# A change to a kernel

A Trainium2 kernel in Tile for eight cores. Each change is traced through the code before it is run; then its result is given, and at the end why.

## The inputs

From the reference program:

~~~python
kernel_name = 'mk_macaron_d1_jaxref_r8_d9d753'
~~~

The reference program's inputs, by name, type and shape, before any split over the cores:

~~~text
L0_attn_x: bfloat16 [32, 256, 128]
L0_attn_Wq: bfloat16 [128, 128]
L0_attn_Wk: bfloat16 [128, 128]
L0_attn_Wv: bfloat16 [128, 128]
L0_attn_Wo: bfloat16 [128, 128]
L0_attn_bo: bfloat16 [128]
L0_ffn_ln1_g: bfloat16 [128]
L0_ffn_ln1_b: bfloat16 [128]
L0_ffn_Wqkv: bfloat16 [128, 384]
L0_ffn_Wproj: bfloat16 [128, 128]
L0_ffn_ln2_g: bfloat16 [128]
L0_ffn_ln2_b: bfloat16 [128]
L0_ffn_Wgate: bfloat16 [128, 8]
L0_ffn_W1: bfloat16 [8, 128, 512]
L0_ffn_b1: bfloat16 [8, 512]
L0_ffn_W2: bfloat16 [8, 512, 128]
L0_ffn_b2: bfloat16 [8, 128]
~~~

## The kernel

This version passes the check below.

~~~python
import math
import ml_dtypes
import numpy as np
import concourse.bass as bass
from concourse import mybir
from concourse.kernels.custom_comms.mesh import tile_mesh_allgather_device
dt = mybir.dt
AF = mybir.ActivationFunctionType
ALU = mybir.AluOpType
AX = mybir.AxisListType
F32, F16, BF16 = dt.float32, dt.float16, dt.bfloat16
GROUP = [list(range(8))]
EPS = 1e-5
CAPACITY = 2048.0
def input_shard_spec():
    return {"L0_attn_x": (("core_a", "core_b", "hbm"), None, None)}
def _f32_consts():
    p = np.arange(128)
    f = (p % 64) // 8 % 4
    inv = (1.0 / 10000.0 ** (np.arange(0, 8, 2, dtype=np.float32) / np.float32(8.0))).astype(np.float32)
    ang = np.arange(256, dtype=np.float32)[None, :] * inv[f][:, None]
    cos, sin = np.cos(ang), np.sin(ang)
    sc = np.float32(1.0 / math.sqrt(8.0))
    expw = np.tile(8.0 - np.arange(8, dtype=np.float32), (128, 1))
    return np.concatenate([cos * sc, sin * sc, cos, sin, expw], axis=1).astype(np.float32)
def _bf16_consts():
    p = np.arange(128)
    ident = np.eye(128)
    tri = (p[:, None] <= p[None, :]).astype(np.float64)
    ones = np.ones((128, 128))
    return np.concatenate([ident, tri, ones], axis=1).astype(ml_dtypes.bfloat16)
BIG = 60000.0
def _f16_consts():
    sel = np.zeros((128, 4, 2, 64))
    for hp in range(2):
        sel[48 + hp, :, hp, :] = 1.0
    r = np.arange(64)
    sel[64:, :, :] = BIG * np.eye(64)[:, None, None, :]
    tq = np.zeros((128, 64))
    tk = np.zeros((128, 64))
    tq[64:] = -BIG * (r[None, :] < r[:, None])
    tk[64:] = -BIG * (r[None, :] > r[:, None])
    return np.concatenate([sel.reshape(128, 512), tq, tk], axis=1).astype(np.float16)
def kernel(tc, ins, outs):
    nc = tc.nc
    V, S, G, T = nc.vector, nc.scalar, nc.gpsimd, nc.tensor
    out = outs[0]
    PS = bass.MemoryType.PSUM
    cf_d = nc.inline_tensor(_f32_consts(), name="cf32")
    cb_d = nc.inline_tensor(_bf16_consts(), name="cbf16")
    rk_d = nc.inline_tensor(
        np.repeat((np.arange(8)[None, :] < np.arange(8)[:, None]).astype(np.float32), 8, axis=1), name="rkmask"
    )
    ch_d = nc.inline_tensor(_f16_consts(), name="cf16")
    with (
        tc.manual_schedule(engines={mybir.EngineType.PE, mybir.EngineType.Activation, mybir.EngineType.DVE}),
        tc.tile_pool(name="const", bufs=1) as cp,
        tc.tile_pool(name="state", bufs=1) as sp,
        tc.tile_pool(name="work", bufs=2) as wp,
        tc.tile_pool(name="small", bufs=3) as mp,
        tc.tile_pool(name="psm", bufs=2, space=PS) as psm,
        tc.tile_pool(name="pst", bufs=3, space=PS) as pst,
        tc.tile_pool(name="psx", bufs=2, space=PS) as psx,
        tc.tile_pool(name="pso", bufs=1, space=PS) as pso,
    ):
        cb = cp.tile([128, 128 * 3], BF16, name="cb")
        nc.scalar.dma_start(out=cb[:], in_=cb_d[:, :])
        xin = [cp.tile([128, 4, 128], BF16, name=f"xin{j}") for j in range(2)]
        xd = ins["L0_attn_x"][:, :, :].rearrange("b (q p) d -> p (b q) d", p=128)
        nc.sync.dma_start(out=xin[0][:], in_=xd[:, 0:4, :])
        rows = cp.tile([36, 128], BF16, name="rows")
        for i, k in enumerate(["L0_ffn_ln1_g", "L0_ffn_ln1_b", "L0_ffn_ln2_g", "L0_ffn_ln2_b"]):
            nc.sync.dma_start(out=rows[32 + i : 33 + i, :], in_=ins[k][:].rearrange("(o d) -> o d", o=1))
        nc.sync.dma_start(out=rows[0:32, :], in_=ins["L0_ffn_b1"][:, :].rearrange("e (c f) -> (e c) f", f=128))
        wqkv = cp.tile([128, 384], BF16, name="wqkv")
        nc.scalar.dma_start(out=wqkv[:], in_=ins["L0_ffn_Wqkv"][:, :])
        ch = cp.tile([128, 640], F16, name="ch")
        nc.scalar.dma_start(out=ch[:], in_=ch_d[:, :])
        cf = cp.tile([128, 1024 + 8], F32, name="cf")
        nc.scalar.dma_start(out=cf[:], in_=cf_d[:, :])
        nc.sync.dma_start(out=xin[1][:], in_=xd[:, 4:8, :])
        wproj = cp.tile([128, 128], BF16, name="wproj")
        nc.sync.dma_start(out=wproj[:], in_=ins["L0_ffn_Wproj"][:, :])
        wg = cp.tile([128, 8], BF16, name="wg")
        nc.sync.dma_start(out=wg[:], in_=ins["L0_ffn_Wgate"][:, :])
        bo = cp.tile([1, 128], BF16, name="bo")
        wa = cp.tile([128, 4, 128], BF16, name="wa")
        b2 = cp.tile([32, 4, 128], BF16, name="b2")
        rkm = cp.tile([128, 64], F32, name="rkm")
        w1 = cp.tile([128, 8, 512], BF16, name="w1")
        w2 = cp.tile([128, 8, 4, 128], BF16, name="w2")
        def load_rest():
            for e in range(0, 8, 2):
                nc.sync.dma_start(
                    out=w1[:, e : e + 2, :], in_=ins["L0_ffn_W1"][e : e + 2, :, :].rearrange("e d f -> d e f")
                )
                nc.sync.dma_start(
                    out=w2[:, e : e + 2, :, :],
                    in_=ins["L0_ffn_W2"][e : e + 2, :, :].rearrange("e (c f) d -> f e c d", f=128),
                )
                yield
            G.memset(b2[:], 0.0)
            for t in range(4):
                nc.sync.dma_start(out=b2[8 * t : 8 * t + 8, t, :], in_=ins["L0_ffn_b2"][:, :])
            yield
            pid = nc.sync.partition_id()
            nc.sync.dma_start(out=rkm[:], in_=rk_d[bass.ds(pid, 1), :].to_broadcast([128, 64]))
            yield
            for i, k in enumerate(["L0_attn_Wq", "L0_attn_Wk", "L0_attn_Wv", "L0_attn_Wo"]):
                nc.sync.dma_start(out=wa[:, i, :], in_=ins[k][:, :])
            nc.sync.dma_start(out=bo[:], in_=ins["L0_attn_bo"][:].rearrange("(o d) -> o d", o=1))
            yield
            for j in range(2):
                for hp in range(2):
                    G.tensor_copy(
                        perm(wap[:, j, :])[:, hp, :, :],
                        wa[:, j, :].rearrange("p (c h i) -> p h i c", h=2, i=8)[:, hp, :, :],
                    )
        tabs = (cf[:, 0:512], cf[:, 512:1024])
        expw = cf[:, 1024:1032]
        idb = cb[:, 0:128]
        trib = cb[:, 128:256]
        oneb = cb[:, 256:384]
        qd = [cp.tile([128, 2, 8, 256], F16, name=f"qd{j}") for j in range(3)]
        kz = [cp.tile([128, 8, 4, 2, 64], F16, name=f"kz{j}") for j in range(3)]
        kd = [cp.tile([128, 2, 8, 256], F16, name=f"kd{j}") for j in range(3)]
        qz = [cp.tile([128, 8, 4, 2, 64], F16, name=f"qz{j}") for j in range(3)]
        zsel = ch[:, 0:512].rearrange("p (o c) -> p o c", o=1).to_broadcast([128, 8, 512])
        def clear_copy(d):
            G.memset(d[:, 1, :, :].rearrange("p a t -> p (a t)").bitcast(F32), 0.0)
        def set_mask(eng, d, c0):
            m = ch[:, c0 : c0 + 64].rearrange("p (o c) -> p o c", o=1).to_broadcast([128, 32, 64])
            eng(d[:, 0, :, :].rearrange("p a (b t) -> p (a b) t", t=64), m)
        def set_select(eng, d):
            eng(d[:].rearrange("p a b h t -> p (a b h t)").rearrange("p (u c) -> p u c", c=512), zsel)
        nhalf = cp.tile([128, 8], F32, name="nhalf")
        V.memset(nhalf[:], -0.5)
        euler = cp.tile([128, 32], F32, name="euler")
        V.memset(euler[:], math.e)
        for d in (kd[0], kd[1]):
            clear_copy(d)
        id16 = cp.tile([128, 128], F16, name="id16")
        V.tensor_copy(id16[:], idb)
        id32 = cp.tile([128, 128], F32, name="id32")
        V.tensor_copy(id32[:], idb)
        scr = [nc.dram_tensor(f"scr{i}", [2, 2, 3, 8, 8, 256], F16) for i in range(12)]
        mscr = [nc.dram_tensor(f"mscr{i}", [2, 8, 4, 64], F16) for i in range(12)]
        vz = [cp.tile([128, 2, 4, 8, 18], F16, name=f"vz{j}") for j in range(2)]
        prob = [cp.tile([128, 6 * 512], F16, name=f"prob{i}") for i in range(2)]
        cols = cp.tile([128, 36], F32, name="cols")
        b1c = cols[:, 0:32].rearrange("p (e c) -> p e c", e=8)
        g1c, be1c, g2c, be2c = (cols[:, 32 + i : 33 + i] for i in range(4))
        perm = lambda a: a.rearrange("p (h i c) -> p h i c", h=2, i=8)
        wqr = cp.tile([128, 4, 128], BF16, name="wqr")
        wvf = cp.tile([128, 128], BF16, name="wvf")
        wap = cp.tile([128, 2, 128], BF16, name="wap")
        wv5 = wqkv[:].rearrange("p (c h s i) -> p s h i c", h=2, s=3, i=8)
        def prepare():
            set_mask(V.tensor_copy, kd[0], 576)
            yield
            prow = psm.tile([128, 36], BF16, tag="m", name="prow")
            T.transpose(prow[:], rows[:], idb[0:36, 0:36])
            V.tensor_copy(cols[:], prow[:])
            yield
            for j in (1, 0):
                r = perm(wqr[:, 2 * j + 1, :])
                for hp in range(2):
                    V.tensor_copy(perm(wqr[:, 2 * j, :])[:, hp, :, :], wv5[:, j, hp, :, :])
                    V.tensor_scalar(
                        out=r[:, hp, 0:4, :], in0=wv5[:, j, hp, 4:8, :], scalar1=-1.0, scalar2=None, op0=ALU.mult
                    )
                    V.tensor_copy(r[:, hp, 4:8, :], wv5[:, j, hp, 0:4, :])
            yield
            set_select(V.tensor_copy, qz[0])
            yield
            V.tensor_copy(
                wvf[:].rearrange("p (h i) -> p h i", i=8),
                wqkv[:].rearrange("p (h s i) -> p h s i", s=3, i=8)[:, :, 2, :],
            )
            for j in range(2):
                G.memset(vz[j][:].rearrange("p a b c d -> p (a b c d)").bitcast(F32), 0.0)
                for hp in range(2):
                    G.memset(vz[j][64 * hp : 64 * hp + 64, :, :, :, 9 * hp + 8 : 9 * hp + 9], 1.0)
            yield
            clear_copy(qd[0])
            set_mask(V.tensor_copy, qd[0], 512)
            yield
            set_select(V.tensor_copy, kz[0])
            yield
            set_mask(V.tensor_copy, kd[1], 576)
            yield
            set_select(V.tensor_copy, qz[1])
            clear_copy(qd[1])
            yield
            set_mask(V.tensor_copy, qd[1], 512)
            yield
            set_select(S.copy, kz[1])
            clear_copy(kd[2])
            yield
            set_mask(G.tensor_copy, kd[2], 576)
            set_select(S.copy, qz[2])
            yield
            clear_copy(qd[2])
            set_mask(G.tensor_copy, qd[2], 512)
            set_select(S.copy, kz[2])
            for t_ in prob:
                G.memset(t_[:, 2048:3072].bitcast(F32), 0.0)
            yield
        x = [sp.tile([128, 4, 128], F32, name=f"x{j}") for j in range(2)]
        xn = [sp.tile([128, 4, 128], F32, name=f"xn{j}") for j in range(2)]
        h2 = [sp.tile([128, 512], F16, name=f"h2_{j}") for j in range(2)]
        h2lo = [sp.tile([128, 512], F16, name=f"h2lo_{j}") for j in range(2)]
        saved = sp.tile([128, 8, 4, 128], F16, name="saved")
        clock, pending, beside = [0], [], []
        def later(n, fn):
            pending.append((clock[0] + n, fn))
        def slot():
            clock[0] += 1
            due = [e_ for e_ in pending if e_[0] <= clock[0]]
            for e_ in due:
                pending.remove(e_)
            for e_ in due:
                e_[1]()
            for g_ in list(beside):
                if next(g_, beside) is beside:
                    beside.remove(g_)
        def run(main):
            for _ in main:
                slot()
        def drain():
            while pending or beside:
                slot()
        def chain(*gens):
            for g_ in gens:
                yield from g_
        order = mybir.DependencyInfo(mybir.DependencyClass.NoSync, mybir.DependencyReason.DATA)
        def act(kind, *args, **kw):
            S.activation(*args, **kw)
        def stats(src, double):
            st = mp.tile([128, 2, 6], F32, tag="bst", name="bst")
            mv = mp.tile([128, 2, 2], F32, tag="mv", name="mv")
            for t in range(2):
                V.bn_stats(st[:, t, :], src[:, t, :])
                V.bn_aggr(mv[:, t, :], st[:, t, :])
            ve = mp.tile([128, 2, 2], F32, tag="ve", name="ve")
            V.tensor_scalar(out=ve[:, 0, :], in0=mv[:, :, 1], scalar1=EPS, scalar2=None, op0=ALU.add)
            if double:
                V.tensor_scalar(
                    out=ve[:, 1, :], in0=mv[:, :, 1], scalar1=1.0 + EPS, scalar2=EPS * EPS, op0=ALU.mult, op1=ALU.add
                )
            n = 2 if double else 1
            r = mp.tile([128, 2, 2], F32, tag="r", name="r")
            G.tensor_tensor(
                out=r[:, 0:n, :], in0=ve[:, 0:n, :], in1=nhalf[:, 0 : 2 * n].rearrange("p (a t) -> p a t", t=2), op=ALU.pow
            )
            return mv, r
        def normalize(dst, src, mv, r):
            nm = mp.tile([128, 2], F32, tag="nmr", name="nmr")
            V.scalar_tensor_tensor(out=nm[:], in0=mv[:, :, 0], scalar=-1.0, in1=r, op0=ALU.mult, op1=ALU.mult)
            for t in range(2):
                S.activation(dst[:, t, :], src[:, t, :], AF.Identity, bias=nm[:, t : t + 1], scale=r[:, t : t + 1])
        def turned(src):
            p = psm.tile([128, 256], F32, tag="m", name="ptr")
            for t in range(2):
                T.transpose(p[:, 128 * t : 128 * t + 128], src[:, t, :], id32[:])
            return p
        def affine(p, gcol, bcol):
            d32 = wp.tile([128, 256], F32, tag="d32", name="d32")
            if gcol is not None:
                S.activation(d32[:], p[:], AF.Identity, bias=bcol, scale=gcol)
            else:
                S.copy(d32[:], p[:])
            return d32
        def split(hi, lo, d32):
            V.tensor_copy(hi, d32[:])
            G.tensor_tensor(out=lo, in0=d32[:], in1=hi, op=ALU.subtract)
        LOAD, TURN = 13, 8
        SC = 1.0 / math.sqrt(8.0)
        flat = lambda a: a.rearrange("p (o f) -> p o f", o=1)
        max_done, score_done = {-3, -2, -1}, {-3, -2, -1}
        def front(A, b, fast=False):
            ly, rope = A["ly"], A["rope"]
            idx = 4 * ly + b
            j, bb = divmod(b, 2)
            while not A["ready"][b]:
                yield
            src = A["src"][j][:, 2 * bb : 2 * bb + 2, :]
            mv, r = stats(src, rope)
            yield
            yield
            xh = wp.tile([128, 2, 128], F32, tag="xh", name="xh")
            normalize(xh, src, mv, r[:, 1 if rope else 0, :])
            if rope:
                for t in range(2):
                    G.tensor_scalar(
                        out=xn[j][:, 2 * bb + t, :], in0=src[:, t, :], scalar1=mv[:, t, 0:1], scalar2=r[:, 0, t : t + 1],
                        op0=ALU.subtract, op1=ALU.mult,
                    )
            yield
            p = turned(xh)
            yield
            d32 = affine(p, g1c if rope else None, be1c)
            yield
            h16 = wp.tile([128, 256], F16, tag="h16", name="h16")
            hlo = wp.tile([128, 256], F16, tag="hlo", name="hlo")
            split(h16[:], hlo[:], d32)
            hdup = wp.tile([128, 4, 2, 64], F16, tag="hdup", name="hdup")
            G.tensor_copy(hdup[:], h16[:].rearrange("p (b o k) -> p b o k", b=4, o=1).to_broadcast([128, 4, 2, 64]))
            yield
            yield
            hl = wp.tile([128, 2, 3, 256], F16, tag="hl", name="hl")
            sd = scr[idx]
            def store(w):
                (V if fast else G).tensor_copy(hl[:, w, 2 if w else 1, :], hl[:, w, 0, :])
                for hp in range(2):
                    nc.sync.dma_start(
                        out=sd[w, hp, :, :, :, :].rearrange("s i c t -> (i c) s t"), in_=hl[64 * hp : 64 * hp + 64, w, :, :]
                    )
            if rope:
                for w in (1, 0):
                    p = psm.tile([128, 2, 256], F32, tag="m", name="pq")
                    for i in range(2):
                        T.matmul(p[:, i, :], wqr[:, 2 * w + i, :], h16[:], start=i == 0, stop=False)
                    for i in range(2):
                        T.matmul(p[:, i, :], wqr[:, 2 * w + i, :], hlo[:], start=False, stop=i == 1)
                    yield
                    t1 = wp.tile([128, 2, 256], F32, tag="t1", name="t1")
                    t3 = wp.tile([128, 256], F32, tag="t3", name="t3")
                    V.tensor_tensor(out=t1[:], in0=p[:], in1=tabs[w].rearrange("p (a t) -> p a t", a=2), op=ALU.mult)
                    (V if fast else G).tensor_tensor(out=t3[:], in0=t1[:, 0, :], in1=t1[:, 1, :], op=ALU.add)
                    if not fast:
                        yield
                    V.tensor_copy(hl[:, w, 0, :], t3[:])
                    (V if fast else G).tensor_tensor(
                        out=hl[:, w, 1 if w else 2, :], in0=t3[:], in1=hl[:, w, 0, :], op=ALU.subtract
                    )
                    store(w)
            else:
                p = psm.tile([128, 2, 256], F32, tag="m", name="pq")
                for i in range(2):
                    T.matmul(p[:, i, :], wap[:, i, :], h16[:], start=i == 0, stop=False)
                for i in range(2):
                    T.matmul(p[:, i, :], wap[:, i, :], hlo[:], start=False, stop=i == 1)
                yield
                for w in (1, 0):
                    f = 1.0 if w else SC
                    S.mul(hl[:, w, 0, :], p[:, w, :], f)
                    V.scalar_tensor_tensor(
                        out=hl[:, w, 1 if w else 2, :], in0=p[:, w, :], scalar=f, in1=hl[:, w, 0, :],
                        op0=ALU.mult, op1=ALU.subtract,
                    )
                    store(w)
            A["stored"].add(b)
            yield
            pv = psm.tile([128, 4, 128], F32, tag="m", name="pv")
            for kb in range(4):
                T.matmul(
                    pv[:, kb, :], hdup[:, kb, :, :].rearrange("p o k -> p (o k)"), wvf[:] if rope else wa[:, 2, :],
                    start=kb == 0, stop=kb == 3,
                )
            yield
            for hp in range(2):
                ps = slice(64 * hp, 64 * hp + 64)
                S.copy(
                    vz[j][ps, bb, :, :, 9 * hp : 9 * hp + 8],
                    pv[ps, :, :].rearrange("p k (c h i) -> p k c h i", h=2, i=8)[:, :, :, hp, :],
                )
        def load_maxima(A, b):
            idx = 4 * A["ly"] + b
            while b not in A["stored"] or idx - 3 not in max_done:
                yield
            n, sd = idx % 3, scr[idx]
            for hp in range(2):
                nc.sync.dma_start(
                    out=kd[n][8 * hp : 8 * hp + 8, :, :, :].rearrange("p c a t -> p c (a t)"),
                    in_=flat(sd[1, hp, 0, :, :, :].rearrange("i c t -> i (c t)")).to_broadcast([8, 2, 2048]),
                )
                nc.sync.dma_start(
                    out=qz[n][8 * hp : 8 * hp + 8, :, :, hp, :],
                    in_=sd[0, hp, 0, :, :, :].rearrange("i c (b t) -> i c b t", b=4),
                )
            A["loaded"][b] = clock[0]
        def load_scores(A, b):
            idx = 4 * A["ly"] + b
            while b not in A["loaded"] or idx - 3 not in score_done:
                yield
            n, sd = idx % 3, scr[idx]
            nc.sync.dma_start(
                out=qd[n][0:48, :, :, :].rearrange("p c a t -> p c (a t)"),
                in_=flat(sd[0, :, :, :, :, :].rearrange("h s i c t -> (h s i) (c t)")).to_broadcast([48, 2, 2048]),
            )
            for hp in range(2):
                nc.sync.dma_start(
                    out=kz[n][24 * hp : 24 * hp + 24, :, :, hp, :],
                    in_=sd[1, hp, :, :, :, :].rearrange("s i c (b t) -> (s i) c b t", b=4),
                )
            A["front"][b] = clock[0]
        def since(A, key, b, n):
            return b in A[key] and clock[0] >= A[key][b] + n
        def maxima(A, b):
            while not since(A, "loaded", b, LOAD) or 4 * A["ly"] + b - 3 not in score_done:
                yield
            for n in range(10):
                max_bank(A, b, n)
                yield
        raws = {}
        def max_bank(A, b, n):
            ly = A["ly"]
            m_ = (4 * ly + b) % 3
            gg, p = divmod(n, 5)
            if n == 0:
                raws[b] = mp.tile([128, 2, 5, 8], F32, tag="raw", name="raw")
            raw = raws[b]
            mx = psx.tile([128, 512], F32, tag="mx", name="mx")
            jobs = [(p, 3, 0), (p, 2, 256), (p, 0, 448)] if p < 4 else [(c, 1, 128 * c) for c in range(4)]
            for x_, (c, i, o) in enumerate(jobs):
                c += 4 * gg
                lw = qz[m_][:, c, i, :, :].rearrange("p h t -> p (h t)")
                if i:
                    T.matmul(
                        mx[:, o : o + 64 * i], lw, kd[m_][:, 1, c, 0 : 64 * i], start=x_ == 0, stop=False
                    )
                t0 = 64 * i
                T.matmul(
                    mx[:, o + 64 * i : o + 64 * i + 64], lw, kd[m_][:, 0, c, t0 : t0 + 64],
                    start=False, stop=x_ == len(jobs) - 1,
                )
            V.tensor_reduce(
                out=raw[:, gg, p, :], in_=mx[:].rearrange("p (s k) -> p s k", k=64), axis=AX.X, op=ALU.max, negate=True
            )
            if n == 9:
                nm = mp.tile([128, 2, 4, 4], F16, tag="nm", name="nm")
                G.tensor_copy(nm[:, :, :, 0], raw[:, :, 0:4, 7])
                V.tensor_reduce(out=nm[:, :, :, 3], in_=raw[:, :, 0:4, 0:4], axis=AX.X, op=ALU.min)
                V.tensor_reduce(out=nm[:, :, :, 2], in_=raw[:, :, 0:4, 4:7], axis=AX.X, op=ALU.min)
                V.tensor_reduce(
                    out=nm[:, :, :, 1], in_=raw[:, :, 4, :].rearrange("p g (c s) -> p g c s", s=2), axis=AX.X, op=ALU.min
                )
                ms = mscr[4 * ly + b]
                def turn():
                    pn = psm.tile([32, 128], F16, tag="m", name="pn")
                    T.transpose(pn[:], nm[:].rearrange("p g c i -> p (g c i)"), id16[:])
                    nmT = mp.tile([32, 128], F16, tag="nmT", name="nmT")
                    S.copy(nmT[:], pn[:])
                    nc.sync.dma_start(
                        out=ms[:, :, :, :].rearrange("h c i q -> (c i) h q"), in_=nmT[:].rearrange("p (h q) -> p h q", h=2)
                    )
                    nc.sync.dma_start(
                        out=qd[m_][48:50, :, :, :].rearrange("p c a t -> p c (a t)"),
                        in_=flat(ms[:, :, :, :].rearrange("h c i q -> h (c i q)")).to_broadcast([2, 2, 2048]),
                    )
                    A["maxed"][b] = clock[0]
                    max_done.add(4 * ly + b)
                later(1, turn)
        def score_bank(A, b, gg, p, pr):
            m_ = (4 * A["ly"] + b) % 3
            st = pst.tile([128, 512], F32, tag="st", name="st")
            if p < 4:
                jobs = [(p, 0, 0, 1, 0), (p, 0, 1, 3, 64), (p, 1, 2, 2, 256), (p, 2, 2, 1, 384), (p, 2, 3, 1, 448)]
            else:
                jobs = [(c, kb, kb, 1, 128 * c + 32 * (kb - 1)) for c in range(4) for kb in (1, 3)]
            for x_, (c, kb, qb, n, o) in enumerate(jobs):
                c += 4 * gg
                t0 = 64 * qb
                T.matmul(
                    st[:, o : o + 64 * n], kz[m_][:, c, kb, :, :].rearrange("p h t -> p (h t)"),
                    qd[m_][:, 0 if kb == qb else 1, c, t0 : t0 + 64 * n], start=x_ == 0, stop=x_ == len(jobs) - 1,
                )
            if p < 4:
                act("exp", pr[:, 512 * p : 512 * p + 512], st[:], AF.Exp)
            else:
                zp = pr[:, 2048:3072].rearrange("p (s z q) -> p s z q", z=2, q=64)
                act("exp", zp[:, :, 1, :], st[:].rearrange("p (s q) -> p s q", q=64), AF.Exp)
        def pv_pair(b, gg, p, pr, po):
            j, bb = divmod(b, 2)
            c = 4 * gg + p
            o, z = 512 * p, 2048 + 256 * p
            first = c == 0
            for qt, kb, o_ in (
                (0, 0, o), (0, 1, z), (1, 0, o + 128), (1, 1, o + 256), (1, 2, o + 384), (1, 3, z + 128),
            ):
                T.matmul(
                    po[:, qt, c, :], pr[:, o_ : o_ + 128], vz[j][:, bb, kb, c, :], start=first, stop=c == 7 and kb == 3,
                )
                first = False
        def weigh(b, po, wo, bias, emit):
            po4 = po[:].rearrange("p a c (h i) -> p a (c h) i", h=2)
            rl = mp.tile([128, 2, 16, 1], F32, tag="rl", name="rl")
            V.reciprocal(rl[:], po4[:, :, :, 8:9])
            on = wp.tile([128, 2, 16, 8], F16, tag="on", name="on")
            V.tensor_tensor(out=on[:], in0=po4[:, :, :, 0:8], in1=rl[:].to_broadcast([128, 2, 16, 8]), op=ALU.mult)
            def turn():
                pt = psm.tile([128, 256], F16, tag="m", name="pt")
                for qb in range(2):
                    T.transpose(pt[:, 128 * qb : 128 * qb + 128], on[:, qb, :, :].rearrange("p h i -> p (h i)"), id16[:])
                oT = wp.tile([128, 256], F16, tag="oT", name="oT")
                S.copy(oT[:], pt[:])
                def out_():
                    py = psm.tile([128, 2, 128], F32, tag="m", name="py")
                    for qb in range(2):
                        T.matmul(py[:, qb, :], oT[:, 128 * qb : 128 * qb + 128], wo, start=qb == 0, stop=qb == 1 and bias is None)
                    if bias is not None:
                        T.matmul(
                            py[:], oneb[0:1, :], bias.rearrange("p (o d) -> p o d", o=1).to_broadcast([1, 2, 128]),
                            start=False, stop=True,
                        )
                    emit(b, py)
                later(2, out_)
            later(2, turn)
        def scores(A, seqs, prev=None):
            po = A.get("po")
            for u in range(2 * seqs[0], 2 * seqs[-1] + 2):
                b, gg = divmod(u, 2)
                while not since(A, "front", b, LOAD) or not since(A, "maxed", b, TURN):
                    yield
                pr = prob[u % 2]
                for p in range(5):
                    score_bank(A, b, gg, p, pr)
                    if gg == 1 and p == 4:
                        score_done.add(4 * A["ly"] + b)
                    weigh_step(A, p)
                    yield
                A["prev"] = (b, gg, pr)
        def scores_end(A):
            for p in range(4):
                weigh_step(A, p)
                yield
        def weigh_step(A, p):
            if A.get("prev") is None or p == 4:
                return
            b, gg, pr = A["prev"]
            if gg == 0 and p == 0:
                A["po"] = pso.tile([128, 2, 8, 18], F32, tag="po", name="po")
            pv_pair(b, gg, p, pr, A["po"])
            if p == 3:
                A["prev"] = None
                if gg == 1:
                    weigh(b, A["po"], A["wo"], A["bias"], A["emit"])
        def tl(tag, dtype=F32):
            return mp.tile([128, 4, 8], dtype, tag=tag, name=tag)
        bc = lambda a: a.rearrange("p (t o) -> p t o", o=1).to_broadcast([128, 4, 8])
        ew = expw.rearrange("p (o e) -> p o e", o=1).to_broadcast([128, 4, 8])
        def onehot(src, mxv, tag):
            w = tl(tag + "w")
            V.tensor_tensor(out=w[:], in0=src, in1=bc(mxv), op=ALU.is_equal)
            V.tensor_tensor(out=w[:], in0=w[:], in1=ew, op=ALU.mult)
            wm = mp.tile([128, 4], F32, tag=tag + "m", name=tag + "m")
            V.tensor_reduce(out=wm[:], in_=w[:], axis=AX.X, op=ALU.max)
            oh = tl(tag + "o")
            V.tensor_tensor(out=oh[:], in0=w[:], in1=bc(wm[:]), op=ALU.is_equal)
            return oh
        def route(j, pg, chosen, done):
            lg = tl("lg")
            V.tensor_copy(lg[:], pg[:])
            mx1 = mp.tile([128, 4], F32, tag="mx1", name="mx1")
            V.tensor_reduce(out=mx1[:], in_=lg[:], axis=AX.X, op=ALU.max)
            ex = tl("ex")
            V.tensor_tensor(out=ex[:], in0=lg[:], in1=bc(mx1[:]), op=ALU.subtract)
            ee = tl("ee")
            if j == 0:
                S.activation(ee[:], ex[:], AF.Exp)
            oh1 = onehot(lg[:], mx1[:], "o1")
            l2 = tl("l2")
            V.scalar_tensor_tensor(out=l2[:], in0=oh1[:], scalar=-3e38, in1=lg[:], op0=ALU.mult, op1=ALU.add)
            mx2 = mp.tile([128, 4], F32, tag="mx2", name="mx2")
            V.tensor_reduce(out=mx2[:], in_=l2[:], axis=AX.X, op=ALU.max)
            oh2 = onehot(l2[:], mx2[:], "o2")
            mkb = mp.tile([128, 4, 8], BF16, tag=f"mkb{j}", name="mkb")
            V.tensor_tensor(out=mkb[:], in0=oh1[:], in1=oh2[:], op=ALU.add)
            chosen(mkb)
            def gates():
                sm = mp.tile([128, 4], F32, tag="sm", name="sm")
                V.tensor_reduce(out=sm[:], in_=ee[:], axis=AX.X, op=ALU.add)
                rs_ = mp.tile([128, 4], F32, tag="rs_", name="rs_")
                V.reciprocal(rs_[:], sm[:])
                ge = mp.tile([128, 4, 8], F32, tag=f"ge{j}", name="ge")
                V.tensor_tensor(out=ge[:], in0=ee[:], in1=bc(rs_[:]), op=ALU.mult)
                V.tensor_tensor(out=ge[:], in0=ge[:], in1=mkb[:], op=ALU.mult)
                done(ge)
            def power():
                G.tensor_tensor(out=ee[:], in0=euler[:].rearrange("p (t e) -> p t e", t=4), in1=ex[:], op=ALU.pow)
                later(11, gates)
            later(*((3, power) if j else (1, gates)))
        def ffn(ly, finish, ready, src):
            A = {
                "ly": ly, "rope": True, "wo": wproj[:], "bias": None, "ready": ready, "src": src,
                "stored": set(), "loaded": {}, "front": {}, "maxed": {},
            }
            ge, mkb, kept = {}, {}, {}
            def emit(b, py):
                j, bb = divmod(b, 2)
                xs = xn[j][:, 2 * bb : 2 * bb + 2, :]
                cs = slice(256 * bb, 256 * bb + 256)
                V.tensor_tensor(out=xs, in0=xs, in1=py[:], op=ALU.add)
                mv, r = stats(xs, False)
                box = {}
                def s1():
                    box["xh"] = wp.tile([128, 2, 128], F32, tag="xh", name="xh")
                    normalize(box["xh"], xs, mv, r[:, 0, :])
                def s2():
                    box["p"] = turned(box["xh"])
                def s3():
                    box["d"] = affine(box["p"], g2c, be2c)
                def s4():
                    split(h2[j][:, cs], h2lo[j][:, cs], box["d"])
                    if bb == 1:
                        A["h2"].add(j)
                def s5():
                    pg = psm.tile([128, 4, 8], F32, tag="m", name="pg")
                    for t in range(4):
                        ts_ = slice(128 * t, 128 * t + 128)
                        T.matmul(pg[:, t, :], h2[j][:, ts_], wg[:], start=t == 0, stop=False)
                    for t in range(4):
                        ts_ = slice(128 * t, 128 * t + 128)
                        T.matmul(pg[:, t, :], h2lo[j][:, ts_], wg[:], start=False, stop=t == 3)
                    later(1, lambda: route(j, pg, lambda m_: mkb.update({j: m_}), lambda g_: ge.update({j: g_})))
                for n, fn in ((2, s1), (3, s2), (4, s3), (5, s4)):
                    later(n, fn)
                if bb == 1:
                    later(7, s5)
            A["emit"], A["h2"] = emit, set()
            def settle():
                while len(mkb) < 2:
                    yield
                tot = psm.tile([128, 8], F32, tag="m", name="tot")
                for t in range(8):
                    T.matmul(tot[:], oneb, mkb[t // 4][:, t % 4, :], start=t == 0, stop=t == 7)
                mine = mp.tile([128, 8], F32, tag="mine", name="mine")
                V.tensor_copy(mine[:], tot[:])
                every = mp.tile([128, 8, 8], F32, tag="every", name="every")
                tile_mesh_allgather_device(tc, every[:], mine[:], "R p f -> S p R f", replica_groups=GROUP)
                yield
                pcs = []
                for j in range(2):
                    pc = psm.tile([128, 4, 8], F32, tag="m", name="pc")
                    T.matmul(pc[:], trib, mkb[j][:], start=True, stop=False)
                    for d in range(1, 4):
                        T.matmul(pc[:, d:4, :], oneb, mkb[j][:, 0 : 4 - d, :], start=False, stop=j == 0 and d == 3)
                    if j:
                        for t in range(4):
                            T.matmul(
                                pc[:], oneb, mkb[0][:, t : t + 1, :].to_broadcast([128, 4, 8]), start=False, stop=t == 3
                            )
                    cn = mp.tile([128, 4, 8], F32, tag=f"cn{j}", name="cn")
                    V.tensor_copy(cn[:], pc[:])
                    pcs.append(cn)
                    yield
                for _ in range(16):
                    yield
                while len(ge) < 2:
                    yield
                wev = mp.tile([128, 8, 8], F32, tag="wev", name="wev")
                V.tensor_tensor(out=wev[:], in0=every[:], in1=rkm[:].rearrange("p (r e) -> p r e", r=8), op=ALU.mult)
                off = mp.tile([128, 8], F32, tag="off", name="off")
                V.tensor_reduce(out=off[:], in_=wev[:].rearrange("p r e -> p e r"), axis=AX.X, op=ALU.add)
                lim = mp.tile([128, 1, 8], F32, tag="lim", name="lim")
                V.tensor_scalar(out=lim[:, 0, :], in0=off[:], scalar1=-1.0, scalar2=CAPACITY, op0=ALU.mult, op1=ALU.add)
                keep = {}
                for j in (1, 0):
                    keep[j] = tl(f"keep{j}")
                    V.tensor_tensor(out=keep[j][:], in0=pcs[j][:], in1=lim[:].to_broadcast([128, 4, 8]), op=ALU.is_le)
                    gk = mp.tile([128, 4, 8], F32, tag=f"gk{j}", name="gk")
                    V.tensor_tensor(out=gk[:], in0=ge[j][:], in1=keep[j][:], op=ALU.mult)
                    kept[j] = gk
                yield
                kp = mp.tile([128, 4, 8], F16, tag="kp", name="kp")
                V.tensor_copy(kp[:], keep[0][:])
                for j in (1, 0):
                    pgt = psm.tile([32, 128], F32, tag="m", name="pgt")
                    T.transpose(pgt[:], kept[j][:].rearrange("p t e -> p (t e)"), id32[:])
                    geT = mp.tile([32, 128], F16, tag=f"geT{j}", name="geT")
                    V.tensor_copy(geT[:], pgt[:])
                    yield
                    if j == 0:
                        while A["saved"] < 8:
                            yield
                        for e in range(0, 8, 2):
                            V.tensor_tensor(
                                out=saved[:, e : e + 2, :, :], in0=saved[:, e : e + 2, :, :],
                                in1=kp[:, :, e : e + 2].rearrange("p t (e o) -> p e t o", o=1).to_broadcast([128, 2, 4, 128]),
                                op=ALU.mult,
                            )
                            yield
                    pb2 = psm.tile([128, 4, 128], F32, tag="m", name="pb2")
                    T.matmul(pb2[:], geT[:], b2[:], start=True, stop=j == 1)
                    if j == 0:
                        for e in range(8):
                            T.matmul(pb2[:], id16[:], saved[:, e, :, :], start=False, stop=e == 7)
                        yield
                    V.tensor_tensor(out=xn[j][:], in0=xn[j][:], in1=pb2[:], op=ALU.add)
                    yield
                finish(0)
            A["settle"], A["saved"] = settle, 0
            def moe():
                units = [(j, e) for j in range(2) for e in range(8)]
                pe = None
                for i in range(17):
                    if i < 16:
                        j, e = units[i]
                        while j not in A["h2"]:
                            yield
                        hm = prob[i % 2][:, 0:2048].rearrange("p (c t) -> p c t", c=4)
                    if i:
                        pj, pe_ = units[i - 1]
                        phm = prob[(i - 1) % 2][:, 0:2048].rearrange("p (c t) -> p c t", c=4)
                        while pj not in (ge if pj == 0 else kept):
                            yield
                        pe = psx.tile([128, 4, 128], F32, tag="mx", name="pe")
                    for c in range(4):
                        if i < 16:
                            ph = pst.tile([128, 512], F32, tag="st", name="ph")
                            T.matmul(ph[:], w1[:, e, 128 * c : 128 * c + 128], h2[j][:], start=True, stop=True)
                            S.activation(hm[:, c, :], ph[:], AF.Gelu, bias=b1c[:, e, c : c + 1])
                        if i:
                            for f in range(4):
                                T.matmul(
                                    pe[:, c, :], phm[:, f, 128 * c : 128 * c + 128], w2[:, pe_, f, :],
                                    start=c == 0 and f == 0, stop=c == 3 and f == 3,
                                )
                            if c == 3 and pj == 0:
                                V.tensor_tensor(
                                    out=saved[:, pe_, :, :], in0=pe[:],
                                    in1=ge[0][:, :, pe_ : pe_ + 1].to_broadcast([128, 4, 128]), op=ALU.mult,
                                )
                                A["saved"] += 1
                            elif c == 3:
                                for t in range(4):
                                    V.scalar_tensor_tensor(
                                        out=xn[1][:, t, :], in0=pe[:, t, :], scalar=kept[1][:, t, pe_ : pe_ + 1],
                                        in1=xn[1][:, t, :], op0=ALU.mult, op1=ALU.add,
                                    )
                        yield
                finish(1)
            A["moe"] = moe
            return A
        def finish_first(j):
            V.scalar_tensor_tensor(out=x[j][:], in0=xn[j][:], scalar=0.5, in1=xin[j][:], op0=ALU.mult, op1=ALU.add)
            for bb in range(2):
                A2["ready"][2 * j + bb] = True
        def emit_mid(b, py):
            j, bb = divmod(b, 2)
            xs = x[j][:, 2 * bb : 2 * bb + 2, :]
            V.tensor_tensor(out=xs, in0=xs, in1=py[:], op=ALU.add)
            A3["ready"][b] = True
        od = out[:, :, :].rearrange("(r b) (q p) d -> p r (b q) d", r=8, p=128)
        def finish_last(j):
            xo = sp.tile([128, 512], BF16, name=f"xo{j}")
            V.scalar_tensor_tensor(
                out=xo[:].rearrange("p (t d) -> p t d", t=4), in0=xn[j][:], scalar=0.5, in1=x[j][:],
                op0=ALU.mult, op1=ALU.add,
            )
            gat = kd[j][:].rearrange("p a c t -> p (a c t)").rearrange("p (r f) -> p r f", r=8).bitcast(BF16)
            tile_mesh_allgather_device(tc, gat, xo[:], "R p f -> S p R f", replica_groups=GROUP)
            for r in range(8):
                nc.sync.dma_start(
                    out=od[:, r, 4 * j : 4 * j + 4, :], in_=gat[:, r, :].rearrange("p (t d) -> p t d", t=4)
                )
        A1 = ffn(0, finish_first, [True] * 4, xin)
        A2 = {
            "ly": 1, "rope": False, "wo": wa[:, 3, :], "bias": bo[0:1, :], "emit": emit_mid, "ready": [False] * 4,
            "src": x, "stored": set(), "loaded": {}, "front": {}, "maxed": {},
        }
        A3 = ffn(2, finish_last, [False] * 4, x)
        beside.append(prepare())
        run(front(A1, 0, fast=True))
        layers = [(A, b) for A in (A1, A2, A3) for b in range(4)]
        beside.append(chain(*(load_maxima(*l) for l in layers)))
        beside.append(chain(*(load_scores(*l) for l in layers)))
        beside.append(chain(front(A1, 1), front(A1, 2), front(A1, 3)))
        beside.append(load_rest())
        run(maxima(A1, 0))
        run(maxima(A1, 1))
        for k in range(2):
            beside.append(chain(*(front(A, b) for A in (A2, A3) for b in (k, 2 + k))))
        beside.append(chain(*(maxima(*l) for l in layers[2:])))
        run(scores(A1, range(4)))
        beside.append(scores_end(A1))
        beside.append(A1["settle"]())
        run(A1["moe"]())
        run(scores(A2, range(4)))
        beside.append(scores_end(A2))
        run(scores(A3, range(4)))
        beside.append(scores_end(A3))
        beside.append(A3["settle"]())
        run(A3["moe"]())
        drain()
~~~

## The check

Each version is built for the chip and then run in the instruction-level simulator with its race detector on. The run must end, and the outputs must be finite and agree with the reference within bounds. A version can fail by a data race, a semaphore race, a deadlock, NaN or inf, wrong values, a read of memory that it has not written, or a refusal by the build. The simulator fills memory that was never written with NaN and refuses most reads of bytes that still belong to an earlier tile. Tile gives a tile its slot at its first write; tiles of one tag take their slots in the order in which the code first writes them, while other ready work may be reordered; a deadlock over slots is found when the kernel is built.

## Change 1, to the kernel above

~~~diff
--- before.py
+++ after.py
@@ -53,7 +53,7 @@
     )
     ch_d = nc.inline_tensor(_f16_consts(), name="cf16")
     with (
-        tc.manual_schedule(engines={mybir.EngineType.PE, mybir.EngineType.Activation, mybir.EngineType.DVE}),
+        tc.manual_schedule(engines={mybir.EngineType.PE}),
         tc.tile_pool(name="const", bufs=1) as cp,
         tc.tile_pool(name="state", bufs=1) as sp,
         tc.tile_pool(name="work", bufs=2) as wp,
@@ -181,31 +181,37 @@
                 G.memset(vz[j][:].rearrange("p a b c d -> p (a b c d)").bitcast(F32), 0.0)
                 for hp in range(2):
                     G.memset(vz[j][64 * hp : 64 * hp + 64, :, :, :, 9 * hp + 8 : 9 * hp + 9], 1.0)
-            yield
+            prepared.add(("m", 0))
+            yield
+            set_mask(V.tensor_copy, kd[1], 576)
+            yield
+            set_select(V.tensor_copy, qz[1])
+            prepared.add(("m", 1))
             clear_copy(qd[0])
+            yield
             set_mask(V.tensor_copy, qd[0], 512)
             yield
             set_select(V.tensor_copy, kz[0])
-            yield
-            set_mask(V.tensor_copy, kd[1], 576)
-            yield
-            set_select(V.tensor_copy, qz[1])
+            prepared.add(("s", 0))
             clear_copy(qd[1])
             yield
             set_mask(V.tensor_copy, qd[1], 512)
-            yield
             set_select(S.copy, kz[1])
+            prepared.add(("s", 1))
             clear_copy(kd[2])
             yield
             set_mask(G.tensor_copy, kd[2], 576)
             set_select(S.copy, qz[2])
+            prepared.add(("m", 2))
             yield
             clear_copy(qd[2])
             set_mask(G.tensor_copy, qd[2], 512)
             set_select(S.copy, kz[2])
+            prepared.add(("s", 2))
             for t_ in prob:
                 G.memset(t_[:, 2048:3072].bitcast(F32), 0.0)
             yield
+        prepared = set()
         x = [sp.tile([128, 4, 128], F32, name=f"x{j}") for j in range(2)]
         xn = [sp.tile([128, 4, 128], F32, name=f"xn{j}") for j in range(2)]
         h2 = [sp.tile([128, 512], F16, name=f"h2_{j}") for j in range(2)]
@@ -241,6 +247,7 @@
             mv = mp.tile([128, 2, 2], F32, tag="mv", name="mv")
             for t in range(2):
                 V.bn_stats(st[:, t, :], src[:, t, :])
+            for t in range(2):
                 V.bn_aggr(mv[:, t, :], st[:, t, :])
             ve = mp.tile([128, 2, 2], F32, tag="ve", name="ve")
             V.tensor_scalar(out=ve[:, 0, :], in0=mv[:, :, 1], scalar1=EPS, scalar2=None, op0=ALU.add)
@@ -278,6 +285,9 @@
         SC = 1.0 / math.sqrt(8.0)
         flat = lambda a: a.rearrange("p (o f) -> p o f", o=1)
         max_done, score_done = {-3, -2, -1}, {-3, -2, -1}
+        def wait(n):
+            for _ in range(n):
+                yield
         def front(A, b, fast=False):
             ly, rope = A["ly"], A["rope"]
             idx = 4 * ly + b
@@ -286,8 +296,7 @@
                 yield
             src = A["src"][j][:, 2 * bb : 2 * bb + 2, :]
             mv, r = stats(src, rope)
-            yield
-            yield
+            yield from wait(1 if fast else 3)
             xh = wp.tile([128, 2, 128], F32, tag="xh", name="xh")
             normalize(xh, src, mv, r[:, 1 if rope else 0, :])
             if rope:
@@ -296,7 +305,7 @@
                         out=xn[j][:, 2 * bb + t, :], in0=src[:, t, :], scalar1=mv[:, t, 0:1], scalar2=r[:, 0, t : t + 1],
                         op0=ALU.subtract, op1=ALU.mult,
                     )
-            yield
+            yield from wait(1 if fast else 4)
             p = turned(xh)
             yield
             d32 = affine(p, g1c if rope else None, be1c)
@@ -306,8 +315,7 @@
             split(h16[:], hlo[:], d32)
             hdup = wp.tile([128, 4, 2, 64], F16, tag="hdup", name="hdup")
             G.tensor_copy(hdup[:], h16[:].rearrange("p (b o k) -> p b o k", b=4, o=1).to_broadcast([128, 4, 2, 64]))
-            yield
-            yield
+            yield from wait(1 if fast else 3)
             hl = wp.tile([128, 2, 3, 256], F16, tag="hl", name="hl")
             sd = scr[idx]
             def store(w):
@@ -367,7 +375,7 @@
                 )
         def load_maxima(A, b):
             idx = 4 * A["ly"] + b
-            while b not in A["stored"] or idx - 3 not in max_done:
+            while b not in A["stored"] or idx - 3 not in max_done or ("m", idx % 3) not in prepared:
                 yield
             n, sd = idx % 3, scr[idx]
             for hp in range(2):
@@ -382,7 +390,7 @@
             A["loaded"][b] = clock[0]
         def load_scores(A, b):
             idx = 4 * A["ly"] + b
-            while b not in A["loaded"] or idx - 3 not in score_done:
+            while b not in A["loaded"] or idx - 3 not in score_done or ("s", idx % 3) not in prepared:
                 yield
             n, sd = idx % 3, scr[idx]
             nc.sync.dma_start(
@@ -451,7 +459,7 @@
                     )
                     A["maxed"][b] = clock[0]
                     max_done.add(4 * ly + b)
-                later(1, turn)
+                later(3, turn)
         def score_bank(A, b, gg, p, pr):
             m_ = (4 * A["ly"] + b) % 3
             st = pst.tile([128, 512], F32, tag="st", name="st")
@@ -505,8 +513,8 @@
                             start=False, stop=True,
                         )
                     emit(b, py)
-                later(2, out_)
-            later(2, turn)
+                later(3, out_)
+            later(4, turn)
         def scores(A, seqs, prev=None):
             po = A.get("po")
             for u in range(2 * seqs[0], 2 * seqs[-1] + 2):
@@ -614,14 +622,15 @@
                         ts_ = slice(128 * t, 128 * t + 128)
                         T.matmul(pg[:, t, :], h2lo[j][:, ts_], wg[:], start=False, stop=t == 3)
                     later(1, lambda: route(j, pg, lambda m_: mkb.update({j: m_}), lambda g_: ge.update({j: g_})))
-                for n, fn in ((2, s1), (3, s2), (4, s3), (5, s4)):
+                for n, fn in ((3, s1), (7, s2), (8, s3), (9, s4)):
                     later(n, fn)
                 if bb == 1:
-                    later(7, s5)
+                    later(13, s5)
             A["emit"], A["h2"] = emit, set()
             def settle():
                 while len(mkb) < 2:
                     yield
+                yield from wait(7)
                 tot = psm.tile([128, 8], F32, tag="m", name="tot")
                 for t in range(8):
                     T.matmul(tot[:], oneb, mkb[t // 4][:, t % 4, :], start=t == 0, stop=t == 7)
@@ -762,11 +771,12 @@
         }
         A3 = ffn(2, finish_last, [False] * 4, x)
         beside.append(prepare())
+        beside.append(front(A1, 1, fast=True))
         run(front(A1, 0, fast=True))
         layers = [(A, b) for A in (A1, A2, A3) for b in range(4)]
         beside.append(chain(*(load_maxima(*l) for l in layers)))
         beside.append(chain(*(load_scores(*l) for l in layers)))
-        beside.append(chain(front(A1, 1), front(A1, 2), front(A1, 3)))
+        beside.append(chain(front(A1, 2), front(A1, 3)))
         beside.append(load_rest())
         run(maxima(A1, 0))
         run(maxima(A1, 1))
~~~

### Trace

1. The diff, in order.
 - `manual_schedule` keeps PE only. Activation and DVE work may now be reordered.
 - `prepare()` reorders the kd/qz/qd/kz initialisers for sets 0 and 1 and adds `prepared.add(...)`. `prepared = set()` follows its definition.
 - `stats` runs both `bn_stats` before both `bn_aggr` (tags bst, mv).
 - `wait(n)` is new. `front` uses 1/1/1 slots when fast and 3/4/3 otherwise (tags xh, h16, hlo, hdup).
 - `load_maxima` and `load_scores` also wait for `prepared`.
 - Delays: maxima `turn` 1→3, `weigh` 2/2→4/3, `emit` 2,3,4,5,7→3,7,8,9,13, and `settle` gains 7 slots before `tot`.
 - `front(A1, 1, fast=True)` runs beside front 0. The later chain keeps 2 and 3.

2. Are the new names bound before use? `prepared` is assigned in the enclosing kernel before `beside.append(prepare())`, and the bodies of the `beside` generators run only from `slot()`. `wait` is defined before `front`, and `settle` sees it as a closure. Both uses are `yield from` inside generators. Closed.

3. Does each `prepared` mark follow its writes? By step of `prepare()`: 1 kd0 mask; 2 cols; 3 wqr; 4 qz0; 5 wvf, vz, ("m",0); 6 kd1 mask; 7 qz1, ("m",1), qd0 clear; 8 qd0 mask; 9 kz0, ("s",0), qd1 clear; 10 qd1 mask, kz1, ("s",1), kd2 clear; 11 kd2 mask, qz2, ("m",2); 12 qd2, kz2, ("s",2), prob zeros. kd0 and kd1 are cleared earlier in straight code. Each mark stands behind both buffers of its set, so the DMA rows overwrite the initial values in code order, and Tile's write-after-write tracking keeps that order on any engine schedule.

4. Could maxima's `turn` write `qd[m_][48:50]` before `set_mask` on qd[2]? `maxima` waits `LOAD` = 13 slots after `loaded`, then runs ten banks, then three more slots. `prepare()` ends at slot 12. Prob's zeros at step 12 also precede the first `score_bank`. Closed by those counts.

5. Front 0 and front 1 together. Each `slot()` runs after a segment of front 0 and advances prepare, then front 1. Front 0's segments: 1 stats, 2 normalize, 3 turned, 4 affine, 5 split, 6 pq for w=1, 7 rotation, store and pq for w=0, 8 store, 9 pv, 10 vz copy.
 - Affine reads `g1c` in segment 4; cols is written at step 2.
 - `wqr` is read in segment 6 and written at step 3.
 - `wvf` is read in segment 9, and vz is written in segment 10; both come from step 5.
 Front 1 follows the same prepare step, so it is never earlier. No read precedes its write in code order.

6. Slots for that pair. Tag m has 2 buffers: prow, turned 0, turned 1, pq 0, pq 1, pq 0', pq 1', pv 0, pv 1. The third tile waits for prow's `cols` copy, which is already emitted. pq 0' follows the `t1` read of pq 0 in the same segment, and pq 1' likewise. xh, h16, hlo, hdup and hl each have two holders against `bufs=2`. Front 1's last segment is run in the first slot of `run(maxima(A1, 0))`, ahead of front 2's stats in the beside list. No third holder appears.

7. Later, two front chains and `emit` share xh, whose life grows from 1 slot to 4 (`s1` at 3, `s2` at 7; `wait(4)` in front). Can three be live with two buffers? Yes in code order: two fronts of A3 (or of A2) and an emit may overlap. The third `normalize` then waits for the first `turned`, which is later in the code. PE stays in code order, but the first `turned` needs only its own xh and an m slot. ACT is no longer held to code order, so a blocked `normalize` does not hold back other ACT work. Each user reads 4 slots after writing, so readers come in writer order and no PE instruction ahead of the first `turned` needs the third xh. No cycle.

8. Can the m slots complete a cycle? A `turned` tile is read one slot later by `affine`, which needs a d32 slot. d32 is freed by `split`, which writes h16 or h2. h16 has at most one holder per front chain, two in all, and a chain's next front starts after its own pq matmuls. `pt`, `py`, `pn` and `tot` are read at once by free DVE or ACT work. `pg` is read a slot later by `lg`. Each reader depends on earlier PE work only.

9. mv and r have three buffers; their users are two fronts and one emit, and emits are 10 slots apart (five banks for each of two units). `normalize` and front's G op free them, though `normalize` may first wait for an xh slot, which an earlier `turned` frees. `on` is written every 10 slots and read after 4; oT after 3 more. nm, read after 3, has three buffers. These hold.

10. Values after the delays. `A["h2"].add(j)` stands in `s4` right after the second split, and moe waits on it. `s5` at 13 comes after `s4` at 9. `settle` waits for both mkb; the seven added slots only postpone `tot`. moe waits on `kept`, and settle is advanced by moe's own yields, so the Python loops end. `max_done.add` sits inside `turn`, so a later load still follows the maxima reads.

11. Does freeing ACT and DVE break an order that Tile cannot see? `bn_stats` and `bn_aggr` communicate through st, and reductions through named tiles. No instruction relies on DVE state left in flops. PSUM accumulation order lives on PE, which remains manual, so `start` still comes first in po and pe. The Trainium skill's VectorE page says DRAIN does not make a same-engine read-after-write safe; those waits come from Tile's dependency tracking whatever the order.

12. The allgather helper's body is left out. Its calls and tiles are unchanged; only surrounding timing and ACT/DVE order differ, and nothing printed shows a dependence on that order. PSUM pools still take 2+3+2+1 = 8 banks. No operand gains a new engine or memory, except that front 1's fast path uses V on SBUF tiles as front 0's does, which is legal.

13. Weighing. The riskiest new access is the third xh write, now live four slots. It closes because `manual_schedule(engines={mybir.EngineType.PE})` leaves ACT free to wait while PE reaches the earlier `turned`. The startup overlap closes on the prepare step order. The unseen helper and the freer schedule leave some doubt. The forecast is a pass.

Verdict before the run: it passes the check (chance of passing: 86 in 100).

### Result

The version passed the check.

## Why change 1 passed

A near version deadlocked:

~~~text
concourse.bass_interp.DeadlockException: Deadlock detected!
Tile pt_3490 (needed by I-3491, InstMatmult from kernel.py::497) is waiting for a slot of tag 'm' of pool 'psm' (bufs=2); all of that tag's slots are held by ptr_3482, pv_3485.
If the tiles on a line above must be live at the same time, raise bufs= for their tag or give some of them another tag.
Core 0, ins I-3492, InstMatmult from kernel.py::497 deadlocked waiting for instruction I-3491, InstMatmult from kernel.py::497 to start in instruction I-3492
Core 0, ins I-3494, InstTensorCopy from kernel.py::499 deadlocked waiting for instruction I-3492, InstMatmult from kernel.py::497 to complete in instruction I-3494
[cut]
~~~

From that version to this one (the hunks that bear on the fault; 3 others are left out):

~~~diff
--- before.py
+++ after.py
@@ -54,5 +54,5 @@
     ch_d = nc.inline_tensor(_f16_consts(), name="cf16")
     with (
-        tc.manual_schedule(engines={mybir.EngineType.PE, mybir.EngineType.Activation, mybir.EngineType.DVE}),
+        tc.manual_schedule(engines={mybir.EngineType.PE}),
         tc.tile_pool(name="const", bufs=1) as cp,
         tc.tile_pool(name="state", bufs=1) as sp,
~~~

The tightest place is tag `m` of `psm`, two slots, when `weigh`'s `turn` comes up while two other `m` tiles are unread. In `slot()` due `pending` work runs before the `beside` generators. So a `ptr` and a `pv` written in one slot (by two fronts: had an emit's `s2` written the `ptr`, its `s3`, queued before the `turn`, would have run `affine` ahead of `pt`) get their readers, `affine` and the `vz` copy, only in a later step, after `pt`'s transposes and `S.copy(oT[:], pt[:])` in the code.

The near version shows this. Its message says `pt` waits while `ptr_3482` and `pv_3485` hold both slots. The ids leave no room for a reader between: two transposes after 3482, four matmuls after 3485, then `pt_3490`, I-3491, I-3492 and copy I-3494. That version keeps Activation in `manual_schedule`. The copy of `pt` then stands ahead of both freeing reads on Activation, and `pt` cannot be written until one of them runs: a cycle.

`tc.manual_schedule(engines={mybir.EngineType.PE})` breaks it. `affine` and the `vz` copy wait on no PE work behind `pt` and may go first. The rule comes from the code and the message.

The `prepared` gates look satisfied whenever they are reached, so they do not shift the slots; no run separates the hunks. The starting kernel also ordered Activation; there, with shorter delays and waits, the three tiles evidently did not meet in this order.

On a chip. No chip run of this version is shown, and a pass in the simulator leaves that open.

The trace in hindsight. Step 8 decided it: with Activation and DVE free, readers of `m` tiles depend on earlier PE work only. It found the mechanism in general form but never listed `pv`, whose copy also comes a slot later and which held a slot in the deadlock, and it did not meet the `ptr`, `pv`, `pt` coincidence. Step 13 ranked "the third xh write" riskiest; the run that failed shows the `m` slots were the tight place. Step 7's "Yes in code order" is false, on the safe side. A2's fronts start only after `settle` has seen both `mkb`, when every A1 emit's `xh` has been read, and `emit_mid` writes no `xh`. A3's fronts are released by `emit_mid` calls at least ten slots apart, while an `xh` lives four. So three are never live together. The pass settles, for this checker, the doubt about the freer schedule. Step 12 rested on the left-out allgather helper.

To carry over. When delays of interleaved generators are changed under a manual schedule, list for each PSUM tag the tiles that can be unread together, and check that no engine held to code order has the next tile's reader ahead of the reads that free its slot.
